# A change to a kernel

A Trainium2 kernel in raw Bass. Each change is traced through the code before it is run; then its result is given, and at the end why.

## The inputs

The reference program's inputs, by name, type and shape:

~~~text
L0_attn_x: float32 [8, 256, 128]
L0_attn_w_qkv: float32 [384, 128]
L0_attn_w_out: float32 [128, 128]
L0_ffn_router_w: float32 [128, 8]
L0_ffn_w_in: float32 [8, 128, 128]
L0_ffn_b_in: float32 [8, 128]
L0_ffn_w_out: float32 [8, 128, 128]
L0_ffn_b_out: float32 [8, 128]
~~~

## The kernel

This version passes the check below. Parts that the changes do not touch are left out, as marked.

~~~python
import concourse.bass as bass
from concourse import mybir
from contextlib import ExitStack
F32 = mybir.dt.float32
F32R = mybir.dt.float32r
BF16 = mybir.dt.bfloat16
ALU = mybir.AluOpType
ACT = mybir.ActivationFunctionType
X_AXIS = mybir.AxisListType.X
P = 128
B = 8
T = 256
E = 128
H = 16
D = E // H
W = 128
NX = 8
PARTS = 3
BLK = PARTS * D
ROWS = PARTS * BLK
KROWS = ROWS + PARTS
QUADS = H // 4
HALF = H // 2
TILES = B * T // P
CH = 512
CT = CH // P
NCH = B * T // CH
VW = 32
SCALE = 1.0 / float(D) ** 0.5
EPS = 1e-5
GATES_AFTER = 5
MASKED = -(2.0 ** 100)
HEAD = 1
class Batch:
    def __init__(self, pair, parity):
        self.pair, self.parity = pair, parity
    def plus(self, k):
        t = self.parity + k
        return Batch(self.pair + t // 2, t % 2)
    def times(self, per, more=0):
        return self.pair * (2 * per) + (per * self.parity + more)
def wait_apart(engine, semaphore, value, passed):
    engine.wait_ge(semaphore, value)
    engine.sem_inc(passed, 1)
def attention_moe(nc, x_t, x, wqkv_t, wout_t, router_w, w_in, b_in_t, w_out, b_out, out):
    q_scratch = nc.dram_tensor("q_scratch", [2 * PARTS * E, T], BF16, kind="Internal").ap()
    k_scratch = nc.dram_tensor("k_scratch", [2 * (2 * PARTS - 1) * E, T], BF16, kind="Internal").ap()
    with ExitStack() as ctx:
        def sb(name, shape, dt=F32):
            return ctx.enter_context(nc.sbuf_tensor(name, shape, dt))
        def sem(name):
            return ctx.enter_context(nc.semaphore(name))
        bank = [ctx.enter_context(nc.psum_tensor(f"bank{i}", [P, 512], F32)) for i in range(8)]
        score_bank, st_bank, o_bank = bank[0:3], bank[3:5], bank[5]
        misc = bank[6:8]
        y_bank = bank[2:6]
        gate_bank, bias_bank = bank[6], bank[7]
        ident = sb("ident", [P, P])
        ident_bf = sb("ident_bf", [P, P], BF16)
        mask_first = sb("mask_first", [P, P], BF16)
        mask_second = sb("mask_second", [P, 2, 64], BF16)
        half_power = sb("half_power", [P, CT])
# ... lines 63 to 67 left out
        w_in_sb = sb("w_in_sb", [P, NX, P])
        w_in_hi = sb("w_in_hi", [P, NX, P], F32R)
        w_in_lo = sb("w_in_lo", [P, NX, P], F32R)
        w_out_sb = sb("w_out_sb", [P, NX, E])
# ... lines 72 to 83 left out
        probs = [sb(f"probs{g}", [P, 3, 4, P]) for g in range(QUADS)]
# ... lines 85 to 93 left out
        x1 = sb("x1_rows", [P, TILES, E])
# ... lines 95 to 103 left out
        gate_c = sb("gate_c", [P, CT, NX])
        gate_t = sb("gate_t", [NX, CH])
        hid = [sb(f"hid{i}", [P, CH]) for i in range(2)]
        acc = sb("acc", [P, CT, E])
        stats2 = sb("stats2", [P, CT, 6])
        moments2 = sb("moments2", [P, CT, 2])
        var2 = sb("var2", [P, CT])
        rstd2 = sb("rstd2", [P, CT])
        y_sb = sb("y_sb", [P, CT, E])
        qkv_w_loaded, out_w_loaded, moe_w_loaded = sem("qkv_w_loaded"), sem("out_w_loaded"), sem("moe_w_loaded")
# ... lines 114 to 117 left out
        sp_passed, pool_passed, dve_passed = sem("sp_passed"), sem("pool_passed"), sem("dve_passed")
        base_ready, ones_ready = sem("base_ready"), sem("ones_ready")
        v_zeroed, v_ones = sem("v_zeroed"), sem("v_ones")
        maxima, x1_kept = sem("maxima"), sem("x1_kept")
        qk_projected, v_projected = sem("qk_projected"), sem("v_projected")
# ... lines 123 to 130 left out
        st_ready, exp_done, masked, pv_done = sem("st_ready"), sem("exp_done"), sem("masked"), sem("pv_done")
# ... lines 132 to 138 left out
        routing, route_shifted, route_exp, gate_done = sem("routing"), sem("route_shifted"), sem("route_exp"), sem("gate_done")
        rank_ready = sem("rank_ready")
        gate_staged, gate_turned, gate_copied, bias_ready = sem("gate_staged"), sem("gate_turned"), sem("gate_copied"), sem("bias_ready")
        hid_ready, gelu_done, y_ready, y_added = sem("hid_ready"), sem("gelu_done"), sem("y_ready"), sem("y_added")
        bias_added, stats2_done, moments2_done = sem("bias_added"), sem("stats2_done"), sem("moments2_done")
        eps2_added, rstd2_done, y_normed, stored = sem("eps2_added"), sem("rstd2_done"), sem("y_normed"), sem("stored")
        block = ctx.enter_context(nc.Block())
        FULL = dict(proj=True, score=True, prob=True, tail=True, turn=True, pv_last=True)
        STEPS_BEFORE = [
# ... lines 148 to 151 left out
        LOOP_STEPS = (3, 7)
        STEPS_AFTER = [
# ... lines 154 to 156 left out
        LAST = Batch(B // 2 - 1, 1)
        LAST_BUT_1 = Batch(B // 2 - 1, 0)
        EARLY, LATE = slice(0, TILES // 2), slice(TILES // 2, TILES)
        def all_steps(engine, step):
            for s, on in STEPS_BEFORE:
                step(Batch(s // 2, s % 2), on, s)
            with engine.Fori(LOOP_STEPS[0] // 2, LOOP_STEPS[1] // 2) as pair:
                step(Batch(pair, 1), FULL, None)
                step(Batch(pair, 1).plus(1), FULL, None)
            for s, on in STEPS_AFTER:
                step(Batch(s // 2, s % 2), on, s)
        @block.sync
        def _(sp):
            def load_xt(b):
                sp.dma_start(xt_sb[b.parity][:, :], x_t[:, bass.ds(b.times(T), T)]).then_inc(xt_loaded[b.parity], 16)
            def load_x(b):
                sp.dma_start(x_sb[b.parity][:, :, :],
                             x[bass.ds(b.times(T), T), :].rearrange("(n p) e -> p n e", p=P)) \
                    .then_inc(x_loaded[b.parity], 16)
            def write_parts(b):
                par = b.parity
                q0, k0 = par * PARTS * E, par * (2 * PARTS - 1) * E
                sp.wait_ge(part_low, b.times(1, 1))
                sp.dma_start(q_scratch[q0:q0 + PARTS * E, :].rearrange("(a r) t -> r a t", a=PARTS),
                             parts[par][:, :, 0, :]).then_inc(scratch_written[par], 16)
                sp.dma_start(k_scratch[k0:k0 + PARTS * E, :].rearrange("(a r) t -> r a t", a=PARTS),
                             parts[par][:, :, 1, :]).then_inc(scratch_written[par], 16)
                sp.dma_start(k_scratch[k0 + PARTS * E:k0 + (2 * PARTS - 1) * E, :]
                             .rearrange("(a r) t -> r a t", a=PARTS - 1),
                             parts[par][:, 0:PARTS - 1, 1, :]).then_inc(scratch_written[par], 16)
                wait_apart(sp, scratch_written[par], b.pair * 48 + 48, sp_passed)
            def stack(b, h, in_use):
                par = b.parity
                if in_use:
                    sp.wait_ge(st_ready, b.plus(-2).times(H, HALF * (h + 1)))
                for scratch, operand, copies, step_r in ((q_scratch, qs, PARTS, 0), (k_scratch, ks, 2 * PARTS - 1, D * H * T)):
                    at = par * copies * E * T + h * HALF * T
                    sp.dma_start(operand[par][h][0:ROWS, :, :],
                                 bass.AP(scratch.tensor, scratch.offset + at, [[step_r, PARTS], [H * T, BLK], [1, HALF * T]])) \
                        .then_inc(stacked[par][h], 16)
            def stack_max(b, h):
                sp.wait_ge(max_copied, b.times(2, h + 1))
                sp.dma_start(qs[b.parity][h][ROWS:KROWS, :, :], max_t[h][:, :]).then_inc(max_stacked[b.parity][h], 16)
            b0, b1 = Batch(0, 0), Batch(0, 1)
            sp.dma_start(wqkv_sb[:, :], wqkv_t).then_inc(qkv_w_loaded, 16)
            sp.dma_start(x_t_sb[:, 0:2 * T], x_t[:, 0:2 * T]).then_inc(x_t_loaded[0], 16)
            load_xt(b0)
            sp.dma_start(wout_sb[:, :], wout_t).then_inc(out_w_loaded, 16)
            load_x(b0)
            load_x(b1)
            sp.dma_start(router_sb[:, :], router_w).then_inc(moe_w_loaded, 16)
            sp.dma_start(b_in_sb[:, :], b_in_t).then_inc(moe_w_loaded, 16)
            sp.dma_start(b_out_sb[:, :], b_out).then_inc(moe_w_loaded, 16)
            sp.dma_start(x_t_sb[:, 2 * T:B * T], x_t[:, 2 * T:B * T]).then_inc(x_t_loaded[1], 16)
            sp.wait_ge(ones_ready, 2)
            write_parts(b0)
            stack(b0, 0, False)
            stack(b0, 1, False)
            load_xt(b1)
            sp.wait_ge(ones_ready, 4)
            write_parts(b1)
            stack(b1, 0, False)
            stack(b1, 1, False)
            sp.dma_start(w_in_sb[:, :, :], w_in.rearrange("e d h -> d e h")).then_inc(moe_w_loaded, 16)
            sp.dma_start(w_out_sb[:, :, :], w_out.rearrange("e h d -> h e d")).then_inc(moe_w_loaded, 16)
            def step(s, on, n):
                if n is None or 3 <= n <= B:
                    wait_apart(sp, resid_done, s.plus(-3).times(1, 1), sp_passed)
                    load_x(s.plus(-1))
                if on["prob"]:
                    stack_max(s.plus(-1), 1)
                if on["proj"]:
                    if n is None or n >= 1:
                        wait_apart(sp, v_projected, s.plus(-1).times(1, 1), sp_passed)
                    load_xt(s.plus(1))
                if on["proj"]:
                    write_parts(s.plus(1))
                    stack(s.plus(1), 0, n is None or n >= 1)
                if on["score"]:
                    stack_max(s, 0)
                if on["proj"]:
                    stack(s.plus(1), 1, n is None or n >= 1)
            all_steps(sp, step)
            with sp.Fori(0, NCH) as c:
                wait_apart(sp, y_normed, c * CT + CT, sp_passed)
                sp.dma_start(out[bass.ds(c * CH, CH), :].rearrange("(n p) e -> p n e", p=P), y_sb[:, :, :]) \
                    .then_inc(stored, 16)
            sp.wait_ge(stored, NCH * 16)
        @block.gpsimd
        def _(pool):
            pool.sem_inc(x1_kept, HEAD)
            pool.memset(ident[:, :], 0.0).then_inc(base_ready, 1)
            pool.memset(ident_bf[:, :], 0.0).then_inc(base_ready, 1)
            pool.memset(mask_first[:, :], 0.0).then_inc(base_ready, 1)
            pool.memset(mask_second[:, :, :], 0.0).then_inc(base_ready, 1)
            pool.memset(half_power[:, :], -0.5).then_inc(base_ready, 1)
            pool.wait_ge(base_ready, 5)
            for m in (ident, ident_bf):
# ... lines 255 to 277 left out
            def first_deviation(b):
                wait_apart(pool, moments_done, b.times(2, 2), pool_passed)
                pool.tensor_scalar(var_eps[:, :], moments[:, :, 1], EPS, None, ALU.add).then_inc(eps_added, 1)
                pool.wait_ge(eps_added, b.times(1, 1))
                pool.tensor_tensor(rstd[:, :], var_eps[:, :], half_power[:, 0:2], ALU.pow).then_inc(rstd_done, 1)
            def keep_x1(b):
                pool.wait_ge(x1_done, b.times(2, 2))
                pool.tensor_copy(x1[:, bass.ds(b.times(2), 2), :], x1_pair[:, :, :]).then_inc(x1_kept, 1)
            def step(s, on, n):
                if on["turn"]:
                    first_deviation(s.plus(-3))
                for g in range(QUADS):
                    if on["prob"]:
                        b = s.plus(-1)
                        wait_apart(pool, exp_done, b.times(H, 4 * g + 4), pool_passed)
                        own, other = probs[g][:, 0:3:2, :, :], probs[g][:, 1, :, :]
                        pool.affine_select(out=own, in_=own, compare_op=ALU.is_ge,
                                           fill=0.0, base=0, pattern=[[0, 2], [0, 4], [1, P]],
                                           channel_multiplier=-1).then_inc(masked, 1)
                        pool.affine_select(out=other, in_=other, compare_op=ALU.is_gt,
                                           fill=0.0, base=0, pattern=[[0, 4], [-1, P]],
                                           channel_multiplier=1).then_inc(masked, 1)
                    if g == 1 and on["turn"]:
                        keep_x1(s.plus(-3))
            all_steps(pool, step)
            for b in (LAST_BUT_1, LAST):
                first_deviation(b)
                keep_x1(b)
            with pool.Fori(0, NCH) as c:
                wait_apart(pool, moments2_done, c * CT + CT, pool_passed)
                pool.tensor_scalar(var2[:, :], moments2[:, :, 1], EPS, None, ALU.add).then_inc(eps2_added, 1)
                pool.wait_ge(eps2_added, c + 1)
                pool.tensor_tensor(rstd2[:, :], var2[:, :], half_power[:, :], ALU.pow).then_inc(rstd2_done, 1)
        @block.scalar
        def _(act):
            def exponentials(b, g, i, in_use):
                k = 4 * g + i
                if i == 0 and in_use:
                    act.wait_ge(pv_done, b.plus(-1).times(QUADS, g + 1))
                act.wait_ge(st_ready, b.times(H, k + 1))
                nc.scalar.activation(probs[g][:, :, i, :], st_bank[k % 2][:, 0:3 * P].rearrange("p (k c) -> p k c", k=3), ACT.Exp, scale=SCALE) \
                    .then_inc(exp_done, 1)
            def copy_max(b, h, in_use):
                act.wait_ge(max_turned, b.times(2, h + 1))
                if in_use:
                    act.wait_ge(max_stacked[b.plus(-1).parity][h], b.plus(-1).pair * 16 + 16)
                nc.scalar.activation(max_t[h][:, :], misc[0][0:PARTS * HALF, :].bitcast(BF16)[:, 0:T], ACT.Copy).then_inc(max_copied, 1)
            def copy_output(b, in_use):
                act.wait_ge(pv_done, b.times(QUADS, QUADS))
                if in_use:
                    act.wait_ge(o_turned, b.plus(-1).times(1, 1))
                nc.scalar.activation(o_t[:, :, :], o_bank[:, :].rearrange("p (t q) -> p t q", t=2), ACT.Copy).then_inc(o_copied, 1)
            def copy_attention(b, in_use):
                act.wait_ge(attn_turned, b.times(1, 1))
                if in_use:
                    act.wait_ge(projected, b.plus(-1).times(1, 1))
                nc.scalar.activation(attn_t[:, :], misc[0][:, 0:T], ACT.Copy).then_inc(attn_copied, 1)
            def copy_x1(b, in_use):
                act.wait_ge(x1_turned, b.times(1, HEAD + 1))
                if in_use:
                    act.wait_ge(x1_lo_done, b.times(1, HEAD))
                    act.wait_ge(logits_ready, b.times(1, HEAD))
                nc.scalar.activation(x1_t[:, :], misc[1][:, 0:T], ACT.Copy).then_inc(x1_copied, 1)
            def copy_logits(b):
                act.wait_ge(logits_ready, b.times(1, HEAD + 1))
                nc.scalar.activation(logits[:, bass.ds(b.times(2), 2), :],
                                     misc[1][:, 0:2 * NX].rearrange("p (n e) -> p n e", n=2), ACT.Copy).then_inc(logits_copied, 1)
            def route_exponentials(tiles, k):
                act.wait_ge(route_shifted, k)
                nc.scalar.activation(route[1][:, tiles, :], route[0][:, tiles, :], ACT.Exp).then_inc(route_exp, 1)
            def step(s, on, n):
                for g in range(QUADS):
                    for i in range(4):
                        if on["prob"]:
                            exponentials(s.plus(-1), g, i, n is None or n >= 2)
                        if (g, i) == (0, 1) and on["proj"]:
                            take_top(s.plus(1), n is None or n >= 1)
                        if (g, i) == (1, 1) and on["score"]:
                            pad_v(s, n is None or n >= 2)
                        if (g, i) == (3, 1) and on["tail"]:
                            copy_attention(s.plus(-2), n is None or n >= 3)
                        if (g, i) == (2, 2) and on["score"]:
                            copy_max(s, 0, n is None or n >= 1)
                        if (g, i) == (3, 2) and on["turn"]:
                            copy_logits(s.plus(-3))
                    if g == 0 and on["pv_last"]:
                        copy_output(s.plus(-2), n is None or n >= 3)
                    if g == 0 and on["prob"]:
                        copy_max(s.plus(-1), 1, n is None or n >= 2)
                    if g == 2 and on["turn"]:
                        copy_x1(s.plus(-3), n is None or n >= 4)
                    if g == 1 and n == B:
                        route_exponentials(EARLY, 1)
            def take_top(b, in_use):
                act.wait_ge(qk_projected, b.times(1, 1))
                if in_use:
                    act.wait_ge(scratch_written[b.parity], b.plus(-2).pair * 48 + 48)
                nc.scalar.activation(parts[b.parity][:, 0, :, :], misc[0][:, :].rearrange("p (a t) -> p a t", a=2), ACT.Copy).then_inc(part_top, 1)
# ... lines 376 to 390 left out
            def gelu(c, e, first):
                act.wait_ge(hid_ready, c * NX + (e + 1))
                if e >= 2 or not first:
                    act.wait_ge(y_ready, c * NX + (e - 1))
                nc.scalar.activation(hid[e % 2][:, :], bank[e % 2][:, :], ACT.Gelu_apprx_tanh,
                                     bias=b_in_sb[:, e:e + 1]).then_inc(gelu_done, 1)
                if e == GATES_AFTER:
                    act.wait_ge(gate_turned, c + 1)
                    nc.scalar.activation(gate_t[:, :], gate_bank[0:NX, :], ACT.Copy).then_inc(gate_copied, 1)
# ... lines 400 to 409 left out
            copy_x1(LAST, True)
            gelu(0, 6, True)
            copy_logits(LAST)
            gelu(0, 7, True)
            route_exponentials(LATE, 2)
            with act.Fori(1, NCH) as c:
                for e in range(NX):
                    gelu(c, e, False)
        @block.vector
        def _(dve):
            links = 0
            def link(ins):
                nonlocal links
                links += 1
                ins.then_inc(routing, 1)
                dve.wait_ge(routing, links)
            def route_shift(tiles, last, k):
                wide = row_stat[0][:, tiles].unsqueeze(2).to_broadcast([P, TILES // 2, NX])
                dve.wait_ge(logits_copied, last.times(1, HEAD + 1))
                link(nc.vector.tensor_reduce(row_stat[0][:, tiles], logits[:, tiles, :], X_AXIS, ALU.max))
                nc.vector.tensor_tensor(route[0][:, tiles, :], logits[:, tiles, :], wide, ALU.subtract).then_inc(route_shifted, 1)
            def choose(tiles, k):
                def wide(ap):
                    return ap[:, tiles].unsqueeze(2).to_broadcast([P, TILES // 2, NX])
                def first_largest(p, one_hot):
                    r4 = route[4][:, tiles, :]
                    link(nc.vector.tensor_reduce(row_stat[3][:, tiles], p, X_AXIS, ALU.max))
                    link(nc.vector.tensor_tensor(r4, p, wide(row_stat[3]), ALU.is_equal))
                    link(nc.vector.tensor_tensor(r4, r4, rank_w[:, tiles, :], ALU.mult))
                    link(nc.vector.tensor_reduce(row_stat[4][:, tiles], r4, X_AXIS, ALU.max))
                    link(nc.vector.tensor_tensor(one_hot, r4, wide(row_stat[4]), ALU.is_equal))
                prob, first, rest_p, second = (route[i][:, tiles, :] for i in (0, 2, 3, 5))
                dve.wait_ge(route_exp, k)
                dve.wait_ge(rank_ready, NX)
                link(nc.vector.tensor_reduce(row_stat[1][:, tiles], route[1][:, tiles, :], X_AXIS, ALU.add))
                link(nc.vector.reciprocal(row_stat[2][:, tiles], row_stat[1][:, tiles]))
                link(nc.vector.tensor_tensor(prob, route[1][:, tiles, :], wide(row_stat[2]), ALU.mult))
                first_largest(prob, first)
                link(nc.vector.scalar_tensor_tensor(rest_p, first, -2.0, prob, ALU.mult, ALU.add))
                first_largest(rest_p, second)
                link(nc.vector.tensor_tensor(second, second, first, ALU.add))
                nc.vector.tensor_tensor(gate[:, tiles, :], second, prob, ALU.mult).then_inc(gate_done, 1)
                dve.wait_ge(gate_done, k)
# ... lines 453 to 489 left out
            def first_residual(b):
                dve.wait_ge(projected, b.times(1, 1))
                dve.wait_ge(x_loaded[b.parity], b.pair * 16 + 16)
                nc.vector.tensor_tensor(resid[:, :, :], misc[1][:, 0:T].rearrange("p (n e) -> p n e", n=2),
                                        x_sb[b.parity][:, :, :], ALU.add).then_inc(resid_done, 1)
            def first_stats(b):
                dve.wait_ge(resid_done, b.times(1, 1))
                for n in range(2):
                    nc.vector.bn_stats(stats[:, n, :], resid[:, n, :]).then_inc(stats_done, 1)
            def first_moments(b):
                wait_apart(dve, stats_done, b.times(2, 2), dve_passed)
                for n in range(2):
                    nc.vector.bn_aggr(moments[:, n, :], stats[:, n, :]).then_inc(moments_done, 1)
# ... lines 503 to 510 left out
            def split_x1(b):
                cols = bass.ds(b.times(T), T)
                dve.wait_ge(x1_copied, b.times(1, 1))
                nc.vector.tensor_copy(x1_hi[:, cols], x1_t[:, :]).then_inc(x1_hi_done, 1)
                dve.wait_ge(x1_hi_done, b.times(1, 1))
                nc.vector.tensor_tensor(x1_lo[:, cols], x1_t[:, :], x1_hi[:, cols].bitcast(F32), ALU.subtract).then_inc(x1_lo_done, 1)
            def max_first_tile(s, g):
                dve.wait_ge(scores_ready, s.times(3 * QUADS, 3 * g + 1))
                nc.vector.tensor_reduce(neg_max[:, 0, 4 * g:4 * g + 4], score_bank[0][:, :].rearrange("p (h c) -> p h c", h=4),
                                        X_AXIS, ALU.max, negate=True).then_inc(maxima, 1)
            def max_second_tile(s, g, u):
                dve.wait_ge(scores_ready, s.times(3 * QUADS, 3 * g + 2 + u))
                nc.vector.tensor_reduce(neg_max[:, 1, 4 * g + 2 * u:4 * g + 2 * u + 2],
                                        score_bank[1 + u][:, 0:384].rearrange("p (h c) -> p h c", h=2),
                                        X_AXIS, ALU.max, negate=True).then_inc(maxima, 1)
            def step(s, on, n):
                for g in range(QUADS):
                    if g == 0 and on["turn"]:
                        first_residual(s.plus(-3))
                    if g == 1 and on["turn"]:
                        first_norm(s.plus(-3), n is None or n >= 4)
                    if on["score"]:
                        if g == 0 and (n is None or n >= 1):
                            dve.wait_ge(max_split, s.plus(-1).times(2, 2))
                        max_first_tile(s, g)
                    if g == 0 and on["turn"]:
                        first_stats(s.plus(-3))
                    if g == 2 and on["tail"]:
                        normalise(s.plus(-2))
                    if g == 3 and on["turn"]:
                        split_x1(s.plus(-3))
                    if g == 0 and n == B:
                        route_shift(EARLY, Batch(B // 4, 0), 1)
                    if g == 3 and n == B:
                        choose(EARLY, 1)
                    if on["score"]:
                        max_second_tile(s, g, 0)
                    if g == 0 and on["turn"]:
                        first_moments(s.plus(-3))
                    if on["score"]:
                        max_second_tile(s, g, 1)
                        if g == 1:
                            split_max(s, 0, n is None or n >= 1)
                        if g == 3:
                            split_max(s, 1, True)
                    if g == 0 and on["proj"]:
                        split_rest(s.plus(1))
                if n == 1:
                    dve.wait_ge(moe_w_loaded, 16 * 5)
                    nc.vector.tensor_copy(w_in_hi[:, :, :], w_in_sb[:, :, :]).then_inc(w_hi_done, 1)
                    dve.wait_ge(w_hi_done, 1)
                    nc.vector.tensor_tensor(w_in_lo[:, :, :], w_in_sb[:, :, :], w_in_hi[:, :, :].bitcast(F32), ALU.subtract).then_inc(w_lo_done, 1)
            dve.sem_inc(x1_lo_done, HEAD)
            for par in range(2):
# ... lines 565 to 568 left out
            def stage_gates(c):
                nc.vector.tensor_copy(gate_c[:, :, :], gate[:, bass.ds(c * CT, CT), :]).then_inc(gate_staged, 1)
                dve.wait_ge(gate_staged, c + 1)
            def add_expert(c, e):
                dve.wait_ge(y_ready, c * NX + (e + 1))
                if e:
                    dve.wait_ge(y_added, c * (NX * CT) + e * CT)
                if e == NX - 1:
                    dve.wait_ge(bias_added, c + 1)
                for n in range(CT):
                    base = x1[:, bass.ds(c * CT + n, 1), :].rearrange("p n e -> p (n e)") if e == 0 else acc[:, n, :]
                    nc.vector.scalar_tensor_tensor(acc[:, n, :], y_bank[e % 4][:, n * E:(n + 1) * E], gate_c[:, n, e:e + 1],
                                                   base, ALU.mult, ALU.add).then_inc(y_added, 1)
            def add_bias(c):
                dve.wait_ge(bias_ready, c + 1)
                dve.wait_ge(y_added, c * (NX * CT) + (NX - 1) * CT)
                nc.vector.tensor_tensor(acc[:, :, :], bias_bank[:, :].rearrange("p (n e) -> p n e", n=CT),
                                        acc[:, :, :], ALU.add).then_inc(bias_added, 1)
            def second_norm(c, first):
                for n in range(CT):
                    dve.wait_ge(y_added, c * (NX * CT) + ((NX - 1) * CT + n + 1))
                    nc.vector.bn_stats(stats2[:, n, :], acc[:, n, :]).then_inc(stats2_done, 1)
                wait_apart(dve, stats2_done, c * CT + CT, dve_passed)
                for n in range(CT):
                    nc.vector.bn_aggr(moments2[:, n, :], stats2[:, n, :]).then_inc(moments2_done, 1)
                dve.wait_ge(rstd2_done, c + 1)
                if not first:
                    dve.wait_ge(stored, c * 16)
                for n in range(CT):
                    nc.vector.tensor_scalar(y_sb[:, n, :], acc[:, n, :], moments2[:, n, 0:1], rstd2[:, n:n + 1],
                                            ALU.subtract, ALU.mult).then_inc(y_normed, 1)
            first_residual(LAST_BUT_1)
            first_stats(LAST_BUT_1)
            first_moments(LAST_BUT_1)
            stage_gates(0)
# ... lines 604 to 614 left out
            add_expert(0, 4)
            split_x1(LAST)
            add_expert(0, 5)
            add_expert(0, 6)
            route_shift(LATE, LAST, 2)
            add_bias(0)
            add_expert(0, 7)
            second_norm(0, True)
            choose(LATE, 2)
            dve.wait_ge(x1_kept, HEAD + B)
            with dve.Fori(1, NCH) as c:
                stage_gates(c)
                for e in range(NX - 1):
                    add_expert(c, e)
                add_bias(c)
                add_expert(c, NX - 1)
                second_norm(c, False)
        @block.tensor
        def _(pe):
            mm = nc.tensor.matmul
            def project_qk(b):
                for a in range(2):
                    last = mm(misc[0][:, a * T:(a + 1) * T], wqkv_sb[:, a * E:(a + 1) * E], x_t_sb[:, bass.ds(b.times(T), T)], start=True, stop=True)
                last.then_inc(qk_projected, 1)
            def project_v(b):
                pe.wait_ge(xt_loaded[b.parity], b.pair * 16 + 16)
                for kt in range(2):
                    last = mm(misc[1][:, kt * E:(kt + 1) * E], xt_sb[b.parity][:, kt * P:(kt + 1) * P], wqkv_sb[:, 2 * E:3 * E], start=True, stop=True)
                last.then_inc(v_projected, 1)
            def scores_first_tile(b, g, in_use):
                q, k = qs[b.parity][g // 2], ks[b.parity][g // 2]
                if g % 2 == 0:
                    pe.wait_ge(stacked[b.parity][g // 2], b.pair * 32 + 32)
                if in_use:
                    pe.wait_ge(maxima, b.times(3 * QUADS, 3 * g - 2))
                mm(score_bank[0][:, :], ident_bf[:, :], mask_first[:, :].unsqueeze(1).to_broadcast([P, 4, P]), start=True, stop=True)
                for i in range(4):
                    h = 4 * (g % 2) + i
                    last = mm(score_bank[0][:, i * P:(i + 1) * P], q[0:ROWS, h, 0:P], k[0:ROWS, h, 0:P], start=False, stop=True, skip_group_check=True)
                last.then_inc(scores_ready, 1)
            def scores_second_tile(b, g, u, in_use):
                q, k = qs[b.parity][g // 2], ks[b.parity][g // 2]
                bank_u = score_bank[1 + u]
                if in_use:
                    pe.wait_ge(maxima, b.times(3 * QUADS, 3 * g - (1 - u)))
                edges = bank_u[:, 0:384].rearrange("p (h a c) -> p h a c", h=2, a=3)[:, :, 0:3:2, :]
                mm(edges, ident_bf[:, :], mask_second[:, :, :].unsqueeze(1).to_broadcast([P, 2, 2, 64]), start=True, stop=True)
                for i in range(2):
                    h = 4 * (g % 2) + 2 * u + i
                    for half in range(2):
                        lo = 64 * half
                        last = mm(bank_u[lo:lo + 64, i * 192:(i + 1) * 192], q[0:ROWS, h, P + lo:P + lo + 64], k[0:ROWS, h, lo:lo + 192],
                                  start=False, stop=True, skip_group_check=True)
                last.then_inc(scores_ready, 1)
            def turned_scores(b, g, i, started):
                q, k = qs[b.parity][g // 2], ks[b.parity][g // 2]
                if g % 2 == 0 and i == 0:
                    pe.wait_ge(max_stacked[b.parity][g // 2], b.pair * 16 + 16)
                n, h = 4 * g + i, 4 * (g % 2) + i
                if started or n >= 2:
                    pe.wait_ge(exp_done, b.times(H, n - 1))
                out_bank = st_bank[n % 2]
                mm(out_bank[:, 0:T], k[0:KROWS, h, 0:P], q[0:KROWS, h, :], start=True, stop=True)
                mm(out_bank[:, T:T + P], k[0:KROWS, h, P:T], q[0:KROWS, h, P:T], start=True, stop=True).then_inc(st_ready, 1)
            def weigh_values(b, g):
                t, s = g // 2, g % 2
                pe.wait_ge(masked, b.times(2 * QUADS, 2 * g + 2))
                if g == 0:
                    pe.wait_ge(v_padded, b.times(4, 4))
                for kt in range(2):
                    for j in range(4):
                        h = 4 * g + j
                        v = v_sb[b.parity][:, kt, h, :]
                        rows = slice(VW * j, VW * (j + 1))
                        if kt == 0:
                            last = mm(o_bank[rows, t * T:(t + 1) * T], v, probs[g][:, 0:2, j, :], start=s == 0, stop=s == 1, skip_group_check=True)
                        else:
                            last = mm(o_bank[rows, t * T + P:(t + 1) * T], v, probs[g][:, 2, j, :], start=False, stop=s == 1, skip_group_check=True)
                last.then_inc(pv_done, 1)
            def turn_max(b, h):
                turned = misc[0][0:PARTS * HALF, :].bitcast(BF16)
                pe.wait_ge(max_split, b.times(2, h + 1))
                for n in range(2):
                    last = nc.tensor.transpose(turned[:, n * P:(n + 1) * P], max_parts[:, n, :, :].rearrange("p a h -> p (a h)"), ident_bf[:, :])
                last.then_inc(max_turned, 1)
# ... lines 700 to 705 left out
            def turn_attention(b):
                pe.wait_ge(normed, b.times(4, 4))
                for n in range(2):
                    last = nc.tensor.transpose(misc[0][:, n * P:(n + 1) * P], attn[:, n, :], ident[:, :])
                last.then_inc(attn_turned, 1)
            def project_out(b):
                pe.wait_ge(attn_copied, b.times(1, 1))
                for n in range(2):
                    last = mm(misc[1][:, n * E:(n + 1) * E], attn_t[:, n * P:(n + 1) * P], wout_sb[:, :], start=True, stop=True)
                last.then_inc(projected, 1)
            def turn_x1(b):
                pe.wait_ge(x1_done, b.times(2, 2))
                for n in range(2):
                    last = nc.tensor.transpose(misc[1][:, n * P:(n + 1) * P], x1_pair[:, n, :], ident[:, :])
                last.then_inc(x1_turned, 1)
            def route_logits(b):
                pe.wait_ge(x1_copied, b.times(1, 1))
                for n in range(2):
                    last = mm(misc[1][:, n * NX:(n + 1) * NX], x1_t[:, n * P:(n + 1) * P], router_sb[:, :], start=True, stop=True)
                last.then_inc(logits_ready, 1)
# ... lines 726 to 730 left out
            pe.wait_ge(part_rest, 1)
            project_qk(Batch(0, 1))
            pe.wait_ge(consts_ready, 7)
            def step(s, on, n):
                loop = n is None
                before = s.plus(-1), s.plus(-2), s.plus(-3)
                for g in range(QUADS):
                    in_use = loop or n > 0 or g > 0
                    if on["score"]:
                        scores_first_tile(s, g, in_use)
                    if on["prob"]:
                        turned_scores(before[0], g, 0, loop or n > 1)
                    if on["score"]:
                        scores_second_tile(s, g, 0, in_use)
                    if on["prob"]:
                        turned_scores(before[0], g, 1, loop or n > 1)
                    if g == 0 and on["proj"]:
                        if n == 1 or n == 2:
                            pe.wait_ge(max_copied, before[0].times(2, 1))
                        else:
                            pe.wait_ge(attn_copied, before[2].times(1, 1))
                        if n == 1:
                            pe.wait_ge(x_t_loaded[1], 16)
                        project_qk(s.plus(1))
                    if g == 1 and on["score"]:
                        if loop or n >= 3:
                            pe.wait_ge(resid_done, before[2].times(1, 1))
                        elif n >= 1:
                            pe.wait_ge(v_padded, before[0].times(4, 4))
                        project_v(s)
                    if g == 3 and on["tail"]:
                        if on["score"]:
                            pe.wait_ge(max_copied, s.times(2, 1))
                        elif on["prob"]:
                            pe.wait_ge(max_copied, before[0].times(2, 2))
                        else:
                            pe.wait_ge(attn_copied, before[2].times(1, 1))
                        turn_attention(before[1])
                    if on["score"]:
                        scores_second_tile(s, g, 1, in_use)
                    if on["prob"]:
                        turned_scores(before[0], g, 2, loop or n > 1)
                    if g == 2 and on["score"]:
                        if on["prob"]:
                            pe.wait_ge(max_copied, before[0].times(2, 2))
                        else:
                            pe.wait_ge(part_rest, 2)
                        turn_max(s, 0)
                    if g == 3 and on["turn"]:
                        route_logits(before[2])
                    if on["prob"]:
                        turned_scores(before[0], g, 3, loop or n > 1)
                    if g == 0 and on["pv_last"]:
                        weigh_values(before[1], QUADS - 1)
                    if g > 0 and on["prob"]:
                        if g == 1 and (loop or n > 1):
                            pe.wait_ge(o_copied, before[1].times(1, 1))
                        weigh_values(before[0], g - 1)
                    if g == 0 and on["prob"]:
                        if on["proj"]:
                            pe.wait_ge(part_rest, s.plus(1).times(1, 1))
                        else:
                            pe.wait_ge(attn_copied, before[2].times(1, 1))
                        turn_max(before[0], 1)
                    if g == 1 and on["tail"]:
                        if on["score"]:
                            pe.wait_ge(v_padded, s.times(4, 4))
                        else:
                            pe.wait_ge(resid_done, before[2].times(1, 1))
                        turn_output(before[1])
                    if g == 2 and on["turn"]:
# ... lines 802 to 874 left out
_OUT = (B, T, E)
def kernel(L0_attn_x, L0_attn_w_qkv, L0_attn_w_out, L0_ffn_router_w, L0_ffn_w_in, L0_ffn_b_in, L0_ffn_w_out, L0_ffn_b_out):
# ... lines 877 to 897 left out
    args = [nc.dram_tensor(name, a.shape, F32, kind="ExternalInput").ap() for name, a in arrays.items()]
    args.append(nc.dram_tensor("out", (B * T, E), F32, kind="ExternalOutput").ap())
# ... lines 900 to 903 left out
~~~

## The check

Each version is built for the chip and then run in the instruction-level simulator with its race detector on. The run must end, and the outputs must be finite and agree with the reference within bounds. A version can fail by a data race, a semaphore race, a deadlock, NaN or inf, wrong values, a read of memory that it has not written, or a refusal by the build. The simulator fills memory that was never written with NaN and refuses most reads of bytes that still belong to an earlier tile.

## Change 1, to the kernel above

~~~diff
--- before.py
+++ after.py
@@ -29,6 +29,7 @@
 SCALE = 1.0 / float(D) ** 0.5
 EPS = 1e-5
 GATES_AFTER = 5
+WARM_UP = 16
 MASKED = -(2.0 ** 100)
 HEAD = 1
 class Batch:
@@ -104,7 +105,6 @@
         gate_c = sb("gate_c", [P, CT, NX])
         gate_t = sb("gate_t", [NX, CH])
         hid = [sb(f"hid{i}", [P, CH]) for i in range(2)]
-        acc = sb("acc", [P, CT, E])
         stats2 = sb("stats2", [P, CT, 6])
         moments2 = sb("moments2", [P, CT, 2])
         var2 = sb("var2", [P, CT])
@@ -157,6 +157,8 @@
         LAST = Batch(B // 2 - 1, 1)
         LAST_BUT_1 = Batch(B // 2 - 1, 0)
         EARLY, LATE = slice(0, TILES // 2), slice(TILES // 2, TILES)
+        def st_banks(spare):
+            return st_bank + score_bank[0:2] if spare else st_bank
         def all_steps(engine, step):
             for s, on in STEPS_BEFORE:
                 step(Batch(s // 2, s % 2), on, s)
@@ -201,24 +203,24 @@
             sp.dma_start(wqkv_sb[:, :], wqkv_t).then_inc(qkv_w_loaded, 16)
             sp.dma_start(x_t_sb[:, 0:2 * T], x_t[:, 0:2 * T]).then_inc(x_t_loaded[0], 16)
             load_xt(b0)
+            load_xt(b1)
             sp.dma_start(wout_sb[:, :], wout_t).then_inc(out_w_loaded, 16)
             load_x(b0)
             load_x(b1)
             sp.dma_start(router_sb[:, :], router_w).then_inc(moe_w_loaded, 16)
             sp.dma_start(b_in_sb[:, :], b_in_t).then_inc(moe_w_loaded, 16)
             sp.dma_start(b_out_sb[:, :], b_out).then_inc(moe_w_loaded, 16)
+            sp.dma_start(w_in_sb[:, :, :], w_in.rearrange("e d h -> d e h")).then_inc(moe_w_loaded, 16)
+            sp.dma_start(w_out_sb[:, :, :], w_out.rearrange("e h d -> h e d")).then_inc(moe_w_loaded, 16)
             sp.dma_start(x_t_sb[:, 2 * T:B * T], x_t[:, 2 * T:B * T]).then_inc(x_t_loaded[1], 16)
             sp.wait_ge(ones_ready, 2)
             write_parts(b0)
             stack(b0, 0, False)
             stack(b0, 1, False)
-            load_xt(b1)
             sp.wait_ge(ones_ready, 4)
             write_parts(b1)
             stack(b1, 0, False)
             stack(b1, 1, False)
-            sp.dma_start(w_in_sb[:, :, :], w_in.rearrange("e d h -> d e h")).then_inc(moe_w_loaded, 16)
-            sp.dma_start(w_out_sb[:, :, :], w_out.rearrange("e h d -> h e d")).then_inc(moe_w_loaded, 16)
             def step(s, on, n):
                 if n is None or 3 <= n <= B:
                     wait_apart(sp, resid_done, s.plus(-3).times(1, 1), sp_passed)
@@ -226,8 +228,7 @@
                 if on["prob"]:
                     stack_max(s.plus(-1), 1)
                 if on["proj"]:
-                    if n is None or n >= 1:
-                        wait_apart(sp, v_projected, s.plus(-1).times(1, 1), sp_passed)
+                    wait_apart(sp, v_projected, s.plus(-1).times(1, 1), sp_passed)
                     load_xt(s.plus(1))
                 if on["proj"]:
                     write_parts(s.plus(1))
@@ -238,10 +239,11 @@
                     stack(s.plus(1), 1, n is None or n >= 1)
             all_steps(sp, step)
             with sp.Fori(0, NCH) as c:
-                wait_apart(sp, y_normed, c * CT + CT, sp_passed)
-                sp.dma_start(out[bass.ds(c * CH, CH), :].rearrange("(n p) e -> p n e", p=P), y_sb[:, :, :]) \
-                    .then_inc(stored, 16)
-            sp.wait_ge(stored, NCH * 16)
+                for half in range(2):
+                    wait_apart(sp, y_normed, c * CT + (2 * half + 2), sp_passed)
+                    sp.dma_start(out[bass.ds(c * CH + half * (CH // 2), CH // 2), :].rearrange("(n p) e -> p n e", p=P),
+                                 y_sb[:, 2 * half:2 * half + 2, :]).then_inc(stored, 16)
+            sp.wait_ge(stored, NCH * 32)
         @block.gpsimd
         def _(pool):
             pool.sem_inc(x1_kept, HEAD)
@@ -304,18 +306,20 @@
                 first_deviation(b)
                 keep_x1(b)
             with pool.Fori(0, NCH) as c:
-                wait_apart(pool, moments2_done, c * CT + CT, pool_passed)
-                pool.tensor_scalar(var2[:, :], moments2[:, :, 1], EPS, None, ALU.add).then_inc(eps2_added, 1)
-                pool.wait_ge(eps2_added, c + 1)
-                pool.tensor_tensor(rstd2[:, :], var2[:, :], half_power[:, :], ALU.pow).then_inc(rstd2_done, 1)
+                for half in range(2):
+                    two = slice(2 * half, 2 * half + 2)
+                    wait_apart(pool, moments2_done, c * CT + (2 * half + 2), pool_passed)
+                    pool.tensor_scalar(var2[:, two], moments2[:, two, 1], EPS, None, ALU.add).then_inc(eps2_added, 1)
+                    pool.wait_ge(eps2_added, c * 2 + (half + 1))
+                    pool.tensor_tensor(rstd2[:, two], var2[:, two], half_power[:, two], ALU.pow).then_inc(rstd2_done, 1)
         @block.scalar
         def _(act):
-            def exponentials(b, g, i, in_use):
+            def exponentials(b, g, i, in_use, spare):
                 k = 4 * g + i
                 if i == 0 and in_use:
                     act.wait_ge(pv_done, b.plus(-1).times(QUADS, g + 1))
                 act.wait_ge(st_ready, b.times(H, k + 1))
-                nc.scalar.activation(probs[g][:, :, i, :], st_bank[k % 2][:, 0:3 * P].rearrange("p (k c) -> p k c", k=3), ACT.Exp, scale=SCALE) \
+                nc.scalar.activation(probs[g][:, :, i, :], st_banks(spare)[k % len(st_banks(spare))][:, 0:3 * P].rearrange("p (k c) -> p k c", k=3), ACT.Exp, scale=SCALE) \
                     .then_inc(exp_done, 1)
             def copy_max(b, h, in_use):
                 act.wait_ge(max_turned, b.times(2, h + 1))
@@ -349,7 +353,7 @@
                 for g in range(QUADS):
                     for i in range(4):
                         if on["prob"]:
-                            exponentials(s.plus(-1), g, i, n is None or n >= 2)
+                            exponentials(s.plus(-1), g, i, n is None or n >= 2, n == B)
                         if (g, i) == (0, 1) and on["proj"]:
                             take_top(s.plus(1), n is None or n >= 1)
                         if (g, i) == (1, 1) and on["score"]:
@@ -410,8 +414,8 @@
             copy_x1(LAST, True)
             gelu(0, 6, True)
             copy_logits(LAST)
+            route_exponentials(LATE, 2)
             gelu(0, 7, True)
-            route_exponentials(LATE, 2)
             with act.Fori(1, NCH) as c:
                 for e in range(NX):
                     gelu(c, e, False)
@@ -569,34 +573,43 @@
             def stage_gates(c):
                 nc.vector.tensor_copy(gate_c[:, :, :], gate[:, bass.ds(c * CT, CT), :]).then_inc(gate_staged, 1)
                 dve.wait_ge(gate_staged, c + 1)
+            def token_rows(c, n):
+                return x1[:, bass.ds(c * CT + n, 1), :].rearrange("p n e -> p (n e)")
             def add_expert(c, e):
                 dve.wait_ge(y_ready, c * NX + (e + 1))
-                if e:
-                    dve.wait_ge(y_added, c * (NX * CT) + e * CT)
-                if e == NX - 1:
-                    dve.wait_ge(bias_added, c + 1)
                 for n in range(CT):
-                    base = x1[:, bass.ds(c * CT + n, 1), :].rearrange("p n e -> p (n e)") if e == 0 else acc[:, n, :]
-                    nc.vector.scalar_tensor_tensor(acc[:, n, :], y_bank[e % 4][:, n * E:(n + 1) * E], gate_c[:, n, e:e + 1],
-                                                   base, ALU.mult, ALU.add).then_inc(y_added, 1)
+                    if e == NX - 1:
+                        if n == 0:
+                            dve.wait_ge(bias_added, c + 1)
+                    elif e:
+                        dve.wait_ge(y_added, c * (NX * CT) + ((e - 1) * CT + n + 1))
+                    nc.vector.scalar_tensor_tensor(token_rows(c, n), y_bank[e % 4][:, n * E:(n + 1) * E], gate_c[:, n, e:e + 1],
+                                                   token_rows(c, n), ALU.mult, ALU.add).then_inc(y_added, 1)
             def add_bias(c):
                 dve.wait_ge(bias_ready, c + 1)
                 dve.wait_ge(y_added, c * (NX * CT) + (NX - 1) * CT)
-                nc.vector.tensor_tensor(acc[:, :, :], bias_bank[:, :].rearrange("p (n e) -> p n e", n=CT),
-                                        acc[:, :, :], ALU.add).then_inc(bias_added, 1)
-            def second_norm(c, first):
-                for n in range(CT):
-                    dve.wait_ge(y_added, c * (NX * CT) + ((NX - 1) * CT + n + 1))
-                    nc.vector.bn_stats(stats2[:, n, :], acc[:, n, :]).then_inc(stats2_done, 1)
-                wait_apart(dve, stats2_done, c * CT + CT, dve_passed)
-                for n in range(CT):
+                rows = x1[:, bass.ds(c * CT, CT), :]
+                nc.vector.tensor_tensor(rows, bias_bank[:, :].rearrange("p (n e) -> p n e", n=CT), rows, ALU.add).then_inc(bias_added, 1)
+            def second_stats(c, half):
+                wait_apart(dve, y_added, c * (NX * CT) + ((NX - 1) * CT + 2 * half + 2), dve_passed)
+                for n in (2 * half, 2 * half + 1):
+                    nc.vector.bn_stats(stats2[:, n, :], token_rows(c, n)).then_inc(stats2_done, 1)
+            def second_moments(c, half):
+                wait_apart(dve, stats2_done, c * CT + 2 * half + 2, dve_passed)
+                for n in (2 * half, 2 * half + 1):
                     nc.vector.bn_aggr(moments2[:, n, :], stats2[:, n, :]).then_inc(moments2_done, 1)
-                dve.wait_ge(rstd2_done, c + 1)
+            def second_norm(c, half, first):
+                dve.wait_ge(rstd2_done, c * 2 + (half + 1))
                 if not first:
-                    dve.wait_ge(stored, c * 16)
-                for n in range(CT):
-                    nc.vector.tensor_scalar(y_sb[:, n, :], acc[:, n, :], moments2[:, n, 0:1], rstd2[:, n:n + 1],
+                    dve.wait_ge(stored, c * 32 + (half * 16 - 16))
+                for n in (2 * half, 2 * half + 1):
+                    nc.vector.tensor_scalar(y_sb[:, n, :], token_rows(c, n), moments2[:, n, 0:1], rstd2[:, n:n + 1],
                                             ALU.subtract, ALU.mult).then_inc(y_normed, 1)
+            def second_statistics(c):
+                second_stats(c, 0)
+                second_stats(c, 1)
+                second_moments(c, 0)
+                second_moments(c, 1)
             first_residual(LAST_BUT_1)
             first_stats(LAST_BUT_1)
             first_moments(LAST_BUT_1)
@@ -615,20 +628,30 @@
             add_expert(0, 4)
             split_x1(LAST)
             add_expert(0, 5)
+            route_shift(LATE, LAST, 2)
             add_expert(0, 6)
-            route_shift(LATE, LAST, 2)
             add_bias(0)
             add_expert(0, 7)
-            second_norm(0, True)
-            choose(LATE, 2)
-            dve.wait_ge(x1_kept, HEAD + B)
-            with dve.Fori(1, NCH) as c:
+            second_statistics(0)
+            def chunk(c, norm_before, routing=()):
                 stage_gates(c)
-                for e in range(NX - 1):
+                add_expert(c, 0)
+                norm_before()
+                for e in range(1, NX - 1):
                     add_expert(c, e)
+                    if e == 2 and routing:
+                        choose(*routing)
                 add_bias(c)
                 add_expert(c, NX - 1)
-                second_norm(c, False)
+                second_statistics(c)
+            def norm(c, first):
+                second_norm(c, 0, first)
+                second_norm(c, 1, first)
+            chunk(1, lambda: norm(0, True), (LATE, 2))
+            dve.wait_ge(x1_kept, HEAD + B)
+            with dve.Fori(2, NCH) as c:
+                chunk(c, lambda: norm(c - 1, False))
+            norm(NCH - 1, False)
         @block.tensor
         def _(pe):
             mm = nc.tensor.matmul
@@ -666,14 +689,18 @@
                         last = mm(bank_u[lo:lo + 64, i * 192:(i + 1) * 192], q[0:ROWS, h, P + lo:P + lo + 64], k[0:ROWS, h, lo:lo + 192],
                                   start=False, stop=True, skip_group_check=True)
                 last.then_inc(scores_ready, 1)
-            def turned_scores(b, g, i, started):
+            def turned_scores(b, g, i, started, spare=False):
                 q, k = qs[b.parity][g // 2], ks[b.parity][g // 2]
                 if g % 2 == 0 and i == 0:
                     pe.wait_ge(max_stacked[b.parity][g // 2], b.pair * 16 + 16)
                 n, h = 4 * g + i, 4 * (g % 2) + i
-                if started or n >= 2:
+                if spare and n >= 4:
+                    pe.wait_ge(exp_done, b.times(H, n - 3))
+                elif spare and n >= 2:
+                    pe.wait_ge(maxima, b.times(3 * QUADS, 3 * QUADS))
+                elif started or n >= 2:
                     pe.wait_ge(exp_done, b.times(H, n - 1))
-                out_bank = st_bank[n % 2]
+                out_bank = st_banks(spare)[n % len(st_banks(spare))]
                 mm(out_bank[:, 0:T], k[0:KROWS, h, 0:P], q[0:KROWS, h, :], start=True, stop=True)
                 mm(out_bank[:, T:T + P], k[0:KROWS, h, P:T], q[0:KROWS, h, P:T], start=True, stop=True).then_inc(st_ready, 1)
             def weigh_values(b, g):
@@ -731,6 +758,8 @@
             pe.wait_ge(part_rest, 1)
             project_qk(Batch(0, 1))
             pe.wait_ge(consts_ready, 7)
+            for _ in range(WARM_UP):
+                mm(bank[1][:, :], ident_bf[:, :], mask_first[:, :].unsqueeze(1).to_broadcast([P, 4, P]), start=True, stop=True)
             def step(s, on, n):
                 loop = n is None
                 before = s.plus(-1), s.plus(-2), s.plus(-3)
@@ -739,11 +768,11 @@
                     if on["score"]:
                         scores_first_tile(s, g, in_use)
                     if on["prob"]:
-                        turned_scores(before[0], g, 0, loop or n > 1)
+                        turned_scores(before[0], g, 0, loop or n > 1, n == B)
                     if on["score"]:
                         scores_second_tile(s, g, 0, in_use)
                     if on["prob"]:
-                        turned_scores(before[0], g, 1, loop or n > 1)
+                        turned_scores(before[0], g, 1, loop or n > 1, n == B)
                     if g == 0 and on["proj"]:
                         if n == 1 or n == 2:
                             pe.wait_ge(max_copied, before[0].times(2, 1))
@@ -769,7 +798,7 @@
                     if on["score"]:
                         scores_second_tile(s, g, 1, in_use)
                     if on["prob"]:
-                        turned_scores(before[0], g, 2, loop or n > 1)
+                        turned_scores(before[0], g, 2, loop or n > 1, n == B)
                     if g == 2 and on["score"]:
                         if on["prob"]:
                             pe.wait_ge(max_copied, before[0].times(2, 2))
@@ -779,7 +808,7 @@
                     if g == 3 and on["turn"]:
                         route_logits(before[2])
                     if on["prob"]:
-                        turned_scores(before[0], g, 3, loop or n > 1)
+                        turned_scores(before[0], g, 3, loop or n > 1, n == B)
                     if g == 0 and on["pv_last"]:
                         weigh_values(before[1], QUADS - 1)
                     if g > 0 and on["prob"]:
~~~

### Trace

1. Diff in order.
- `WARM_UP = 16` is added, `acc` goes, and `st_banks(spare)` names banks 3, 4, 0, 1.
- SP: `load_xt(b1)`, `w_in_sb` and `w_out_sb` loads move earlier. `v_projected` is awaited in every projecting step. Each chunk's store becomes two, both on `stored`.
- Pool: `var2` and `rstd2` are computed by halves. `eps2_added` and `rstd2_done` count 2 per chunk.
- ACT: `exponentials` takes `spare` (step 8), and `route_exponentials(LATE, 2)` precedes `gelu(0, 7)`.
- DVE: experts accumulate in place in `x1`. Statistics and norm are split, with the norm of c-1 placed inside chunk c. `route_shift` and `choose` for LATE move.
- PE: warm-up matmuls go into bank 1, and `turned_scores` uses four banks at n == B.

2. Early loads. Can the unconditional `v_projected` wait hang? At n = 0 the value would be -1*2 + (1+1) = 0, already met. The step list is left out, but proj at 0 would repeat `write_parts(b1)`, against the 48-per-pair count of `scratch_written`; the prologue already does batch 1. For n >= 1 nothing changes. `moe_w_loaded` still receives five loads, and the printed wait is `16 * 5`, the full total, so no subset can meet it. Any other wait on it would be in left-out lines. The moved weight loads write their own named buffers, which no printed instruction uses earlier.

3. Warm-up. Are operands ready? `pe.wait_ge(consts_ready, 7)` stands directly before, and the same `ident_bf`/`mask_first` operands feed `scores_first_tile`. Output is 512 fp32 columns, one bank. The first `scores_second_tile` then writes bank 1 with `start=True`; the Trainium skill's PSUM page says matmuls start and complete in program order. DVE reads bank 1 only after `scores_ready`. Closed.

4. Spare banks at step 8, b = batch 7, H = 16.
- n = 0 and 1: bank 3 waits 112-1 = 111, bank 4 waits 112, the last users of each from batch 6.
- n = 2, 3: banks 0 and 1 wait `maxima` at 84+12 = 96, all score readings of batch 7.
- n = 4: waits 113, exponential 0 from bank 3. n = 15: waits 124, exponential 11 from bank 1.
- ACT picks `k % 4` from the same list, under `st_ready`. The mapping agrees. The first later expert writes to banks 0 and 1 lie in left-out lines, so their guard is not visible.

5. Accumulation in `x1`. Does each read follow its write? Expert 1, n = 0 waits `c*32 + 1`; n = 3 waits `c*32 + 4`. Expert 6, n = 3 waits `c*32 + 24`. `add_bias` waits +28, and expert 7 waits `bias_added` c+1. Half 0 of the statistics waits +30, half 1 +32. All match. Operands remain one PSUM tensor plus SBUF data, legal for VectorE.
Who wrote the base rows? Pool's `keep_x1`. Chunk 1 uses tiles 4 to 7 (batches 2 and 3) before `dve.wait_ge(x1_kept, HEAD + B)`. The earlier guard would sit in `first_norm` or the lines before `add_expert(0, 4)`, left out; it remains undetermined. Chunk 2 follows the full wait.

6. Moved routing. Can DVE and ACT block? ACT order is copy_x1, gelu 6, copy_logits, exponentials 2, gelu 7. DVE order is split_x1, expert 5, route_shift 2, expert 6. The shift needs `logits_copied`, which follows gelu 6 and not expert 6's addition. Exponentials need only the shift. Gelu 7 then lets expert 7 proceed. `choose(LATE, 2)` after e = 2 of chunk 1 writes tiles 8 to 15; chunk 1 has already staged tiles 4 to 7 and chunk 2 stages later. No printed cycle.

7. Second norm. For c = 0 Pool waits 2, then 4 on `moments2_done`, and `rstd2_done` becomes 1, 2. DVE waits 1, 2. For c = 3 it is 7, 8. `moments2` of chunk c-1 is overwritten after the norm of c-1, behind the `wait_apart` on `stats2_done`, which counts `bn_stats` that DVE issues after that norm; Pool's read of it is finished because that norm waited for `rstd2_done`. Closed.

8. Stores, SP side:
`wait_apart(sp, y_normed, c * CT + (2 * half + 2), sp_passed)` then a DMA with `.then_inc(stored, 16)`.
c = 0: after `y_normed` 2, store A (chunk 0, half 0) is issued; after 4, store B (chunk 0, half 1). Nothing on SP waits for A between them. Chunk 1 issues C and D after 6 and 8. Total 8*16 = 128 = `NCH * 32`, so the final wait is sound.

9. Stores, DVE side:
`dve.wait_ge(stored, c * 32 + (half * 16 - 16))`.
Norm of chunk 1, half 0 waits 16, meant as "A has landed", before rewriting `y_sb` rows 0 and 1. Half 1 waits 32, meant as "A and B".
Question: can something other than A supply the 16? A and B can both be in flight, because norm 0 raises `y_normed` to 4 with no wait on `stored`. The Trainium skill's DMA page says a transfer's 16 comes from engines finishing independently, completion is not FIFO per issuing engine, and two DMAs in flight sharing one semaphore can satisfy a threshold before the first has landed. Ten of A's increments and six of B's reach 16 while A is still reading `y_sb`. One SP queue does not order them.

10. Does anything else order A before the rewrite? Between norm 0 and norm 1 DVE performs the rest of chunk 1, `choose` and chunk 2's first expert; those take time but wait on nothing produced by A. So the wait at 16 is the sole guard, and it is ambiguous.
Half 1 is no better: after norm 1's half 0, `y_normed` is 6, so C may be issued before DVE reaches the wait at 32. A, part of B and part of C can meet 32. In the loop, norm 2 waits 48 and 64, and the final norm 80 and 96, with the same ambiguity.

11. Comparison with the old form: it waited `c * 16` with one store per chunk, and the next store needed `y_normed` that DVE raised only after that wait. Only one transfer was outstanding, so its full value was unambiguous. Other shared counters, `scratch_written` at 48 and `stacked` at 32 per pair, are likewise awaited at the total issued. The split lost that property.

12. Weighing. The counts are arithmetically right, so no hang follows, and values would probably come out right in a typical timing. The fault is the `stored` wait at 16, which increments of two unordered DMAs can meet; it is present on every schedule as a missing order, and the overwrite of `y_sb` is its consequence. The wait itself comes before the overwriting access, so the forecast is a semaphore race on `stored`, ahead of a data race on `y_sb`. The left-out guards on banks 0 and 1 and on `x1` are lesser uncertainties.

Verdict before the run: it fails with a semaphore race (chance of passing: 10 in 100).

### Result

The version failed with a semaphore race.

~~~text
SemaphoreRace: DVE (I-4007) waits for semaphore $187 stored >= 16, which can be met by SP (I-275) (incremented it to 16) and also by SP (I-286) (incremented it to 32): on hardware the wait may pass after either.
~~~

## Why change 1 failed

Another version passed the same check. Against the failing version:

~~~diff
--- before.py
+++ after.py
@@ -141,7 +141,8 @@
         gate_staged, gate_turned, gate_copied, bias_ready = sem("gate_staged"), sem("gate_turned"), sem("gate_copied"), sem("bias_ready")
         hid_ready, gelu_done, y_ready, y_added = sem("hid_ready"), sem("gelu_done"), sem("y_ready"), sem("y_added")
         bias_added, stats2_done, moments2_done = sem("bias_added"), sem("stats2_done"), sem("moments2_done")
-        eps2_added, rstd2_done, y_normed, stored = sem("eps2_added"), sem("rstd2_done"), sem("y_normed"), sem("stored")
+        eps2_added, rstd2_done, y_normed = sem("eps2_added"), sem("rstd2_done"), sem("y_normed")
+        stored = [sem(f"stored{i}") for i in range(2)]
         block = ctx.enter_context(nc.Block())
         FULL = dict(proj=True, score=True, prob=True, tail=True, turn=True, pv_last=True)
         STEPS_BEFORE = [
@@ -242,8 +243,9 @@
                 for half in range(2):
                     wait_apart(sp, y_normed, c * CT + (2 * half + 2), sp_passed)
                     sp.dma_start(out[bass.ds(c * CH + half * (CH // 2), CH // 2), :].rearrange("(n p) e -> p n e", p=P),
-                                 y_sb[:, 2 * half:2 * half + 2, :]).then_inc(stored, 16)
-            sp.wait_ge(stored, NCH * 32)
+                                 y_sb[:, 2 * half:2 * half + 2, :]).then_inc(stored[half], 16)
+            for half in range(2):
+                sp.wait_ge(stored[half], NCH * 16)
         @block.gpsimd
         def _(pool):
             pool.sem_inc(x1_kept, HEAD)
@@ -601,7 +603,7 @@
             def second_norm(c, half, first):
                 dve.wait_ge(rstd2_done, c * 2 + (half + 1))
                 if not first:
-                    dve.wait_ge(stored, c * 32 + (half * 16 - 16))
+                    dve.wait_ge(stored[half], c * 16)
                 for n in (2 * half, 2 * half + 1):
                     nc.vector.tensor_scalar(y_sb[:, n, :], token_rows(c, n), moments2[:, n, 0:1], rstd2[:, n:n + 1],
                                             ALU.subtract, ALU.mult).then_inc(y_normed, 1)
~~~

`dve.wait_ge(stored, c * 32 + (half * 16 - 16))` asks for 32 + 0 - 16 = 16 at `c` = 1, `half` = 0. It is meant to say that the first half-store of chunk 0 has read `y_sb`. Norm 0 raises `y_normed` to 4 without waiting on `stored`, so SP can issue both half-stores of chunk 0 before any completes. Each adds 16 to the one counter. These are likely I-275 (to 16) and I-286 (to 32); the message gives only ids and values.

The deciding rule is in the message and in the Trainium skill's DMA page: two DMAs in flight on one semaphore can reach a threshold before the first has landed.

The old code stored once per chunk and waited `c * 16`. The next store needed `y_normed`, raised only after that wait, so one store was outstanding.

The repair's `stored[half]`, in the declaration, `.then_inc(stored[half], 16)`, `dve.wait_ge(stored[half], c * 16)` and the final waits, restores this per half: the next store on a counter follows the wait on it. That cures the fault.

A run on a chip could give wrong output (not run): DVE may overwrite `y_sb` rows 0 and 1 while the first store still reads them, sending a later chunk's rows to `out`.

The trace in hindsight. The forecast was right. Step 9 decided it, with step 10 showing no other guard. Recounted: `c` = 1 waits 16 and 32, `c` = 2 waits 48 and 64, the last norm 80 and 96; eight stores give 128. Step 4's 111, 112, 96, 113 and 124 and step 5's 24, 28, 30 and 32 also agree.



Steps 2, 4 and 5 rested partly on left-out lines: other `moe_w_loaded` waits, the expert writes into banks 0 and 1, and the guard on `x1` before chunk 1. The passing version keeps all of these, so the check accepts them. The final wait, which step 8 found sound, was split only because the counter was. The lesser doubts of step 12 are not faults under the check; on a chip they are not run.

To carry over. When one store is split into several DMAs on one semaphore, check for each partial-count wait whether a later DMA on that semaphore can be issued both before the wait has passed and before the DMAs that the wait counts have completed; if it can, give each in-flight part its own semaphore.
